# A change to a kernel

A Trainium2 kernel in raw Bass. Each change is traced through the code before it is run; then its result is given, and at the end why.

## The inputs

From the reference program:

~~~python
kernel_name = 'mk_adaln_d1_jaxref_r8_2682d9'
_drawn_inputs = setup_inputs
def setup_inputs(seed: int=0):
    np.random.seed(seed)
    _w = jnp.asarray
    def _L0_attn_setup():
        import jax, jax.numpy as jnp
        import numpy as np
        DIM_IN, DIM_K, DIM_V, NH = (128, 128, 128, 16)
        DK, DV = (DIM_K // NH, DIM_V // NH)
        key = jax.random.key(seed)
        kx, kq, kk, kv = jax.random.split(key, 4)
        x = jax.random.normal(kx, (4, 256, DIM_IN), dtype=jnp.float32)
        Wq = jax.random.normal(kq, (DIM_K, DIM_IN), dtype=jnp.float32) / np.sqrt(DIM_IN)
        Wk = jax.random.normal(kk, (DK, DIM_IN), dtype=jnp.float32) / np.sqrt(DIM_IN)
        Wv = jax.random.normal(kv, (DV, DIM_IN), dtype=jnp.float32) / np.sqrt(DIM_IN)
        return {'x': x, 'Wq': Wq, 'Wk': Wk, 'Wv': Wv}
    _L0_attn_in = _L0_attn_setup()
    def _L0_ffn_setup():
        import jax, jax.numpy as jnp
        import numpy as np
        TOP_K = 2
        key = jax.random.key(seed)
        ks = jax.random.split(key, 6)
        B, T, H, E, F = (2, 256, 128, 8, 512)
        s = 0.02
        return {'hidden_states': jax.random.normal(ks[0], (B, T, H), dtype=jnp.float32), 'router_w': jax.random.normal(ks[1], (E, H), dtype=jnp.float32) * s, 'w1': jax.random.normal(ks[2], (E, F, H), dtype=jnp.float32) * s, 'b1': jax.random.normal(ks[3], (E, F), dtype=jnp.float32) * s, 'w2': jax.random.normal(ks[4], (E, H, F), dtype=jnp.float32) * s, 'b2': jax.random.normal(ks[5], (E, H), dtype=jnp.float32) * s}
    _L0_ffn_in = _L0_ffn_setup()
    _L0_c = _w((lambda *s: np.random.randn(*s).astype(np.float32) * 0.05)(8, 128))
    _L0_wmod = _w((lambda *s: np.random.randn(*s).astype(np.float32) * 0.05)(128, 6 * 128) * 128 ** (-0.5))
    _d = {'L0_attn_x': _L0_attn_in['x'], 'L0_attn_Wq': _L0_attn_in['Wq'], 'L0_attn_Wk': _L0_attn_in['Wk'], 'L0_attn_Wv': _L0_attn_in['Wv'], 'L0_ffn_router_w': _L0_ffn_in['router_w'], 'L0_ffn_w1': _L0_ffn_in['w1'], 'L0_ffn_b1': _L0_ffn_in['b1'], 'L0_ffn_w2': _L0_ffn_in['w2'], 'L0_ffn_b2': _L0_ffn_in['b2'], 'L0_c': _L0_c, 'L0_wmod': _L0_wmod}
    _x0 = _d['L0_attn_x']
    _d['L0_attn_x'] = jax.random.normal(jax.random.fold_in(jax.random.key(seed), 1), (8, 512, 128), dtype=_x0.dtype)
    del _x0
    return _d
def setup_inputs(seed=0):
    import zlib
    import numpy as np
    out = dict(_drawn_inputs(seed))
    spreads = {}
    factors = {'L0_ffn_router_w': 6.366,
     'L0_ffn_w1': 6.052,
     'L0_ffn_b1': 8.0,
     'L0_ffn_w2': 5.951,
     'L0_ffn_b2': 8.0}
    for name, (base, spread) in spreads.items():
        noise = np.random.default_rng([zlib.crc32(name.encode()), seed]).standard_normal(out[name].shape)
        drawn = base * np.exp(spread * noise) if base else spread * noise
        out[name] = jnp.asarray(drawn.astype(out[name].dtype))
    for name, factor in factors.items():
        out[name] = (out[name] * factor).astype(out[name].dtype)
    return out
~~~

## The kernel

This version passes the check below. Parts that the changes do not touch are left out, as marked.

~~~python
import concourse.bass as bass
from concourse import mybir
from contextlib import ExitStack
FP32 = mybir.dt.float32
BF16 = mybir.dt.bfloat16
I32 = mybir.dt.int32
ALU = mybir.AluOpType
ACT = mybir.ActivationFunctionType
AX = mybir.AxisListType
B, S, D = 8, 512, 128
NH, DK = 16, 8
T = S // 128
NT = B * T
E, F = 8, 512
FC = F // 128
TS = 128
NST = (2 * B * S + E * (TS - 1)) // TS
ROWS = NST * TS // 128
G = 4
NG = NH // G
SCALE = DK ** -0.5
EPS = 1e-5
QUAD = 32
MT = 8
CONSTS = 4 * 128 + E + NT + MT + 1
# ... lines 26 to 39 stand in the diff
    def __init__(self, eng, sem, at=0, passed=None):
        self.eng, self.sem, self.at, self.passed = eng, sem, at, passed
    def link(self, ins):
        ins.then_inc(self.sem, 1)
        self.at = self.at + 1
        self.eng.wait_ge(self.sem, START + self.at)
        if self.passed:
            self.eng.sem_inc(self.passed, 1)
def split_in_three(own, whole, rest, part):
    own.link(own.eng.tensor_copy(part[0], whole))
# ... lines 50 to 58 stand in the diff
    turns = (count - most) // depth
    with eng.Fori(0, turns) as i:
        for step in range(depth):
            for stage, ahead in stages:
                stage(i * depth + (step + ahead), (step + ahead) % depth)
    for t in range(depth * turns, count):
        for stage, ahead in stages:
            if t + ahead < count:
                stage(t + ahead, (t + ahead) % depth)
def adaln_block(nc, x, wq_t, wk_t, wv_t, router_t, w1_t, b1_t, w2_t, b2, c_t, wmod, constants, shift_rows, out):
# ... lines 69 to 75 left out
    with ctx:
        def sb(name, shape, dt=FP32):
            return ctx.enter_context(nc.sbuf_tensor(name, shape, dt))
        semaphores = {name: ctx.enter_context(nc.semaphore(name)) for name in (SEMAPHORES + FROM_ZERO).split()}
        sem = semaphores.get
        X = sb("X", [128, NT, D])
        consts = sb("consts", [128, CONSTS])
        ident, before, ones = (consts[:, 128 * n:128 * (n + 1)] for n in range(3))
# ... lines 84 to 100 left out
        mod_row = sb("mod_row", [128, B, 4, D])
        GA, SB, CB, GB = range(4)
        eps = sb("eps", [128, 1])
        zero = sb("zero", [128, 1])
        ps = ctx.enter_context(nc.psum_tensor("ps", [128, 8 * 512], FP32))
        def bank(n, count=1):
            return ps[:, 512 * n:512 * (n + count)]
# ... lines 108 to 110 left out
        ln_stats = sb("ln_stats", [128, NT, 6])
        XC = 4
        LOADED = 4 * 16
        c_loaded, loaded, experts_loaded = sem("c_loaded"), sem("loaded"), sem("experts_loaded")
        x_arrived = [sem(f"x_arrived{c}") for c in range(XC)]
        passed, dve_own, silu_exp, silu_done = sem("passed"), sem("dve_own"), sem("silu_exp"), sem("silu_done")
        mod_own, diag_done = sem("mod_own"), sem("diag_done")
        mod_out = sem("mod_out")
        batch_loaded = [sem(f"batch_loaded{p}") for p in (0, 1)]
        col_done, row_done, row_out = sem("col_done"), sem("row_done"), sem("row_out")
        const_set, op_set, rows_loaded = sem("const_set"), sem("op_set"), sem("rows_loaded")
        stat_own, var_done, std_done = sem("stat_own"), sem("var_done"), sem("std_done")
        LOADS = 3 + 3 + 1
        def load_operands(eng, b, p):
            for blk in range(3):
                at = QUAD * blk
                eng.dma_start(Q[p][at:at + 3 * DK, :, :].rearrange("p h t -> p (h t)"),
                              q_parts[bass.ds(b, 1), blk, :, :, :].rearrange("a d h t -> d (a h t)").partition_broadcast(3)
                              ).then_inc(batch_loaded[p], 16)
                eng.dma_start(K[p][at:at + 3 * DK, :, :], k_parts[bass.ds(b, 1), :, :].rearrange("a p t -> p a t")
                              .to_broadcast([3 * DK, 2, S])).then_inc(batch_loaded[p], 16)
            eng.dma_start(V[p][:].rearrange("p t c -> p (t c)"),
# ... lines 133 to 150 stand in the diff
                    eng.sem_inc(sem(name), START)
            @block.sync
            def _(eng):
                eng.dma_start(cT[:], c_t).then_inc(c_loaded, 16)
                eng.dma_start(wm[:], wmod).then_inc(c_loaded, 16)
                eng.dma_start(consts[:], constants).then_inc(loaded, 16)
                eng.dma_start(wq[:], wq_t).then_inc(loaded, 16)
                eng.dma_start(wk[:], wk_t).then_inc(loaded, 16)
                eng.dma_start(wv[:], wv_t).then_inc(loaded, 16)
            @block.scalar
            def _(eng):
                rows = x.rearrange("b (t p) d -> p (b t) d", p=128)
                for c, arrived in enumerate(x_arrived):
                    these = slice(c * NT // XC, (c + 1) * NT // XC)
                    eng.dma_start(X[:, these, :], rows[:, these, :]).then_inc(arrived, 16)
# ... lines 166 to 174 left out
        ln_mean, ln_rstd, ln_tmp = (sb(n, [128, NT]) for n in ("ln_mean", "ln_rstd", "ln_tmp"))
        diag = sb("diag", [D, B, 4, D])
        with nc.Block() as block:
# ... lines 178 to 204 left out
            def _(eng):
                own = Chain(eng, dve_own)
                eng.memset(eps[:], EPS).then_inc(const_set, 1)
                eng.memset(zero[:], 0.0).then_inc(const_set, 1)
                eng.wait_ge(silu_exp, START + 1)
# ... lines 210 to 212 left out
                eng.sem_inc(silu_done, 1)
                for c, arrived in enumerate(x_arrived):
                    eng.wait_ge(arrived, START + 16)
                    for n in range(c * NT // XC, (c + 1) * NT // XC):
                        eng.bn_stats(ln_stats[:, n, :], X[:, n, :]).then_inc(stat_own, 1)
                eng.wait_ge(mod_out, START + 1)
                own = Chain(eng, mod_own)
                scales, gates = mod_T[:, 1:5:3, :], mod_T[:, 2:6:3, :]
                own.link(eng.tensor_scalar(scales, scales, 1.0, None, ALU.add))
                own.link(eng.tensor_scalar(sign[:], gates, 0.0, 2.0, ALU.is_ge, ALU.mult))
                own.link(eng.tensor_scalar(sign[:], sign[:], -1.0, None, ALU.add))
                own.link(eng.tensor_tensor(gates, gates, sign[:], ALU.mult))
# ... lines 225 to 231 stand in the diff
            def _(eng):
                eng.wait_ge(c_loaded, START + 32)
                eng.wait_ge(silu_done, START + 1)
                for k in range(6):
                    ins = eng.matmul(bank(7)[:, k * B:(k + 1) * B], wm[:, D * k:D * (k + 1)], siluT[:], start=True, stop=True)
                ins.then_inc(col_done, 1)
# ... lines 238 to 240 left out
        stored = [sem(f"stored{n}") for n in range(SETS)]
        STORES = 3 * 16
        with ExitStack() as c1:
            def sb1(name, shape, dt=FP32):
                return c1.enter_context(nc.sbuf_tensor(name, shape, dt))
            xn = [sb1(f"xn{p}", [128, T, D]) for p in (0, 1)]
            hT = [sb1(f"hT{p}", [D, S]) for p in (0, 1)]
            rest = [sb1(f"rest{p}", [D, 2, S]) for p in (0, 1)]
            xn_done, xT_done, hT_done, proj_done, hi_done, rest_done, mid_done, lo_done, v_set, v_copied = (
                sem(n) for n in ("xn_done", "xT_done", "hT_done", "proj_done", "hi_done", "rest_done", "mid_done", "lo_done", "v_set", "v_copied"))
            def projected(p, n):
                return bank(4 * p + 1 + n)[0:(D, DK)[n], :]
            with nc.Block() as block:
                @block.vector
                def _(eng):
# ... lines 256 to 261 left out
                    def normalize(b, k):
                        p = k % 2
                        eng.wait_ge(xT_done, START + b - 1)
                        for t in range(T):
                            eng.tensor_scalar(xn[p][:, t, :], one(X, b * T + t), ln_mean[:, bass.ds(b * T + t, 1)],
                                              ln_rstd[:, bass.ds(b * T + t, 1)], ALU.subtract, ALU.mult).then_inc(xn_done, 1)
# ... lines 268 to 279 left out
                def _(eng):
                    def modulate(b, k):
                        p = k % 2
                        eng.wait_ge(xT_done, START + b + 1)
                        eng.wait_ge(proj_done, START + b - 1)
                        nc.scalar.activation(hT[p][:], bank(4 * p), ACT.Identity, bias=mod_T[:, 0, bass.ds(b, 1)],
                                             scale=mod_T[:, 1, bass.ds(b, 1)]).then_inc(hT_done, 1)
# ... lines 287 to 334 left out
                def _(eng):
# ... lines 336 to 346 left out
                    eng.wait_ge(op_set, START + 5)
                    for b in (0, 1):
                        eng.wait_ge(stored[b], START + STORES)
                        load_operands(eng, b, b)
                    with eng.Fori(1, B // SETS) as i:
# ... lines 352 to 357 stand in the diff
            P = [sb2(f"P{p}", [128, G, S]) for p in (0, 1)]
            neg_max = [sb2(f"neg_max{p}", [128, G * T]) for p in (0, 1)]
            neg_max_T = [sb2(f"neg_max_T{p}", [G * T, 128]) for p in (0, 1)]
            max_rest = [sb2(f"max_rest{p}", [G * T, 128]) for p in (0, 1)]
# ... lines 362 to 368 stand in the diff
            X1_OPS = T + 1
            GP = 2 * NG
            ring_full, ring_used, score_done, exp_done, pv_done, att_out, recip_done = (
                sem(n) for n in ("ring_full", "ring_used", "score_done", "exp_done", "pv_done", "att_out", "recip_done"))
            max_split, x1_own = sem("max_split"), sem("x1_own")
            shift_loaded = [sem(f"shift_loaded{p}") for p in (0, 1)]
# ... lines 375 to 388 left out
            def ring_place(i, last, *unit):
                n = ring_units(last).index(unit)
                return i * TURN + (FIRST + n), bank(4 + n % RING)
# ... lines 392 to 396 left out
            with nc.Block() as block:
                @block.sync
                def _(eng):
                    def shift(n_split, m):
# ... lines 401 to 422 left out
                def _(eng):
# ... lines 424 to 455 left out
                    def turn(i, last):
# ... lines 457 to 476 left out
                        values(i, GP - 1, T - 1, range(G))
                        back(ring_place(i, last, "sums turned", GP - 1), i, GP - 1)
                    eng.wait_ge(batch_loaded[0], START + 16 * LOADS)
                    def modulation_row(b):
                        eng.wait_ge(row_out, START + b - 3)
# ... lines 482 to 489 stand in the diff
                    eng.wait_ge(row_out, START + B)
                    with eng.Fori(0, B // 2 - 1) as i:
                        turn(i, False)
                    turn(B // 2 - 1, True)
                @block.scalar
                def _(eng):
                    def out_of_bank(i, m):
                        eng.wait_ge(pv_done, START + i * (GP * T) + (m + 1) * T)
                        nc.scalar.copy(att_u[m % 2][:], bank(7)).then_inc(att_out, 1)
                    def turn(i):
                        for m in range(GP):
                            for s in range(T):
                                eng.wait_ge(pv_done, START + i * (GP * T) + m * T + s - 1)
                                for u in range(2):
                                    eng.wait_ge(score_done, START + i * (GP * T * 2) + (m * T + s) * 2 + u + 1)
                                    nc.scalar.activation(P[s % 2][:, 2 * u:2 * u + 2, :],
                                                         bank(2 * u, 2).rearrange("p (j t) -> p j t", j=2),
                                                         ACT.Exp, bias=zero[:], scale=SCALE).then_inc(exp_done, 1)
# ... lines 508 to 519 stand in the diff
                        eng.wait_ge(ring_full, START + place[0] + 1)
                        eng.tensor_reduce(neg_max[m % 2][:, j * T + s:j * T + s + 1], place[1], AX.X, ALU.max,
                                          negate=True).then_inc(ring_used, 1)
                    def take_turned(place, n, m):
                        eng.wait_ge(ring_full, START + place[0] + 1)
                        eng.wait_ge(max_split, START + (n - 1) * 4)
                        eng.tensor_copy(neg_max_T[m % 2][:], place[1][0:G * T, 0:128]).then_inc(ring_used, 1)
                    def normalize(place, i, m):
                        p, g = m // NG, m % NG
                        sums = place[1].rearrange("p (t j c) -> p t j c", t=T, j=G)
                        eng.wait_ge(ring_full, START + place[0] + 1)
                        eng.reciprocal(recip[m % 2][:], sums[:, :, :, DK]).then_inc(recip_done, 1)
                        eng.wait_ge(recip_done, START + i * GP + m + 1)
                        if g == 0:
                            eng.wait_ge(x1_own, START + (i * 2 + p - 1) * X1_OPS)
                        eng.tensor_tensor(att[p][:, :, g * G * DK:(g + 1) * G * DK].rearrange("p t (j d) -> p t j d", j=G),
                                          sums[:, :, :, 0:DK],
                                          recip[m % 2][:, :, :, None].to_broadcast([128, T, G, DK]), ALU.mult).then_inc(ring_used, 1)
                    def turn(i, last):
                        for m in range(GP):
                            for s in range(T):
                                for j in range(G):
                                    if not (last and m >= GP - 2):
                                        take_maximum(ring_place(i, last, "maximum", m + 2, s, j), m + 2, s, j)
                                    if s == 0 and j == 1 and not (last and m == GP - 1):
                                        take_turned(ring_place(i, last, "maxima turned", m + 1), i * GP + m + 1, m + 1)
                                    if s == 2 and j == 1 and m > 0:
                                        normalize(ring_place(i, last, "sums turned", m - 1), i, m - 1)
# ... lines 548 to 554 stand in the diff
                            take_maximum(start_place("maximum", m, n // G, n % G), m, n // G, n % G)
                        if m == 0:
                            take_turned(start_place("maxima turned", 0), 0, 0)
# ... lines 558 to 563 stand in the diff
                        p = m % 2
                        own = Chain(eng, max_split, n * 4, passed)
                        eng.wait_ge(ring_used, START + place[0] + 1)
                        eng.wait_ge(shift_loaded[p], START + (n - p) * 24)
                        eng.sem_inc(passed, 1)
                        split_in_three(own, neg_max_T[p][:], max_rest[p][:], [max_parts[p][:, part, :] for part in range(3)])
                    def add(place, i, p):
                        b = i * 2 + p
                        own = Chain(eng, x1_own, b * X1_OPS)
                        eng.wait_ge(ring_used, START + place[0] + 1)
                        for t in range(T):
                            ga = mod_row[:, bass.ds(b, 1), GA, :].rearrange("p a d -> p (a d)")
                            eng.tensor_tensor(gated[:, t, :], att[p][:, t, :], ga, ALU.mult).then_inc(x1_own, 1)
                        eng.wait_ge(x1_own, START + b * X1_OPS + T)
                        x1 = X[:, bass.ds(b * T, T), :]
                        eng.tensor_tensor(x1, x1, gated[:], ALU.add).then_inc(x1_own, 1)
                        eng.wait_ge(x1_own, START + (b + 1) * X1_OPS)
                    def turn(i, last):
                        for m in range(GP):
                            if not (last and m == GP - 1):
# ... lines 584 to 590 stand in the diff
                        turn(i, False)
                    turn(B // 2 - 1, True)
        logits = sb("logits", [128, NT, E])
        hn = [sb(f"hn{p}", [128, T, D]) for p in (0, 1)]
# ... lines 595 to 618 stand in the diff
                        eng.tensor_tensor(xn[p][:], xn[p][:], cb, ALU.mult).then_inc(cb_done, 1)
                    def turned(b, p):
                        eng.wait_ge(h2T_done, START + b + 1)
                        eng.wait_ge(route_done, START + b - 1)
                        eng.tensor_copy(hT[p][:], bank(4 * p)).then_inc(h2T_out, 1)
                    def out_of_bank(b, p):
# ... lines 625 to 633 stand in the diff
                        eng.wait_ge(h2T_done, START + b - 1)
                        eng.wait_ge(h_stored[p], START + (b - p) * 8)
                        eng.tensor_tensor(hn[p][:], xn[p][:], sbias, ALU.add).then_inc(xn_used, 1)
                    pipeline(eng, B, [(batch, 0)])
                @block.sync
                def _(eng):
                    def batch(b, p):
                        eng.wait_ge(xn_used, START + b + 1)
                        eng.dma_start(h_rows[bass.ds(b * S, S), :].rearrange("(t p) d -> p t d", p=128), hn[p][:]).then_inc(h_stored[p], 16)
                    pipeline(eng, B, [(batch, 0)])
                @block.scalar
                def _(eng):
                    def normalize(b, p):
# ... lines 647 to 663 stand in the diff
                        eng.wait_ge(xn_used, START + b + 1)
                        eng.wait_ge(h2T_out, START + b - 1)
                        for t in range(T):
                            ins = eng.transpose(bank(4 * p)[:, 128 * t:128 * (t + 1)], hn[p][:, t, :], ident)
                        ins.then_inc(h2T_done, 1)
                    def route(b, p):
                        eng.wait_ge(h2T_out, START + b + 1)
                        eng.wait_ge(lT_out, START + b - 1)
# ... lines 672 to 674 left out
                        ins.then_inc(route_done, 1)
                    def back(b, p):
                        eng.wait_ge(lT_out, START + b + 1)
                        eng.wait_ge(logit_out, START + b - 1)
                        eng.transpose(bank(4 * p + 2)[:, 0:128], lT[p][:], ident).then_inc(logit_done, 1)
# ... lines 680 to 684 left out
        with ExitStack() as c4:
            def sb4(name, shape, dt=FP32):
                return c4.enter_context(nc.sbuf_tensor(name, shape, dt))
            best = sb4("best", [128, 2, NT])
            hot = sb4("hot", [128, 2, NT, E])
            masked = sb4("masked", [128, NT, E])
# ... lines 691 to 699 stand in the diff
            tiles = sb4("tiles", [128, E])
            tiles_to = sb4("tiles_to", [128, E])
            base = sb4("base", [128, E])
            beyond = sb4("beyond", [1, NST, E])
            expert_f = sb4("expert_f", [1, NST])
# ... lines 705 to 713 left out
            marks_made, tiled, numbered, marks_used = sem("marks_made"), sem("tiled"), sem("numbered"), sem("marks_used")
# ... lines 715 to 718 left out
            top_own, gap_done, share_done, ranks_done = (sem(n) for n in ("top_own", "gap_done", "share_done", "ranks_done"))
            def over_experts(a):
                return a[:, :, None].to_broadcast([128, NT, E])
            def over_tiles(a):
                return a[:, None, :].to_broadcast([128, NT, E])
            with nc.Block() as block:
# ... lines 725 to 742 stand in the diff
                    own.link(eng.tensor_scalar(gap[:], share[:], 1.0, None, ALU.add))
# ... lines 744 to 759 stand in the diff
                        own.link(eng.tensor_tensor(masked[:], hot[:, n, :, :], work[:], ALU.mult))
                        own.link(eng.tensor_reduce(place[:, :, n], masked[:], AX.X, ALU.add))
                    own.link(eng.tensor_copy(place_i[:], place[:]))
                    own.link(eng.tensor_scalar(place_i[:], place_i[:], 7, None, ALU.logical_shift_right))
                    own.link(eng.tensor_copy(high[:], place_i[:]))
                    own.link(eng.scalar_tensor_tensor(place[:], high[:], -128.0, place[:], ALU.mult, ALU.add))
                    def marks(u, p):
                        eng.wait_ge(tiled, START + (u - 1) * (MT // 2))
                        eng.wait_ge(numbered, START + u - 1)
                        eng.tensor_tensor(is_high[p][:], line[:, None, 0:ROWS].to_broadcast([128, MT, ROWS]),
                                          choices(high_part, u).to_broadcast([128, MT, ROWS]), ALU.is_equal).then_inc(marks_made, 1)
                        eng.wait_ge(marks_used, START + u - 1)
                        eng.tensor_tensor(is_low[p][:], line[:, None, :].to_broadcast([128, MT, 128]),
                                          choices(low_part, u).to_broadcast([128, MT, 128]), ALU.is_equal).then_inc(marks_made, 1)
# ... lines 774 to 781 left out
                    sums = bank(2)[:, 0:2 * ROWS].rearrange("p (a k) -> p a k", a=2)
# ... lines 783 to 791 left out
                def _(eng):
                    nc.scalar.preload_act_table(ACT.Exp)
                    eng.wait_ge(gap_done, START + 1)
                    nc.scalar.activation(share[:], gap[:], ACT.Exp, bias=zero[:]).then_inc(share_done, 1)
                    def tiles_of(u, p):
                        eng.wait_ge(marks_made, START + u * 2 + 1)
                        eng.wait_ge(marks_used, START + u - 1)
                        for q in range(MT // 2):
                            nc.scalar.activation(by_high[p][:, 2 * q:2 * q + 2, 0, :], is_high[p][:, 2 * q:2 * q + 2, :], ACT.Copy,
                                                 scale=tile_after[:, bass.ds(u * (MT // 2) + q, 1)]).then_inc(tiled, 1)
# ... lines 802 to 808 stand in the diff
                    def add_marks(u, p, first=False, final=False):
                        eng.wait_ge(marks_made, START + (u + 1) * 2)
                        eng.wait_ge(tiled, START + (u + 1) * (MT // 2))
                        eng.wait_ge(numbered, START + u + 1)
                        for k in range(MT):
                            ins = eng.matmul(bank(2)[:, 0:2 * ROWS], is_low[p][:, k, :], by_high[p][:, k, :, :].rearrange("p a k -> p (a k)"),
                                             start=first and k == 0, stop=final and k == MT - 1)
                        ins.then_inc(marks_used, 1)
# ... lines 817 to 831 left out
        with ExitStack() as c5:
# ... lines 833 to 844 left out
            from_ready, w_copied, xsT_done, xsT_out, up_done, gelu_done, down_done, y_out = (
                sem(n) for n in ("from_ready", "w_copied", "xsT_done", "xsT_out", "up_done", "gelu_done", "down_done", "y_out"))
            def expert_of(eng, t):
                return eng.value_load(tile_expert[0:1, bass.ds(t, 1)], min_val=0, max_val=E - 1)
            with nc.Block() as block:
# ... lines 850 to 889 left out
                def _(eng):
                    def gelu(t, p):
                        eng.wait_ge(down_done, START + t - DEPTH + 1)
                        eng.wait_ge(up_done, START + t + 1)
                        for c in range(FC):
                            nc.scalar.activation(hid[p][:, c, :], bank(p)[:, TS * c:TS * (c + 1)], ACT.Gelu,
                                                 bias=w1_now[p][:, F + c:F + c + 1]).then_inc(gelu_done, 1)
# ... lines 897 to 921 left out
        with ExitStack() as c6:
# ... lines 923 to 928 left out
            first_done, mix_own, sum_done = sem("first_done"), sem("mix_own"), sem("sum_done")
# ... lines 930 to 932 left out
            with nc.Block() as block:
# ... lines 934 to 946 left out
                def _(eng):
                    def batch(b, p):
                        eng.wait_ge(y_loaded[p], START + (b - p + DEPTH) * (16 // DEPTH))
                        eng.wait_ge(mix_own, START + (b - DEPTH + 1) * MIX_OPS)
                        for t in range(T):
                            nc.scalar.activation(first[p][:, t, :], y[p][:, t, 0, :], ACT.Copy,
                                                 scale=one(weight, b * T + t)[:, 0:1]).then_inc(first_done, 1)
# ... lines 954 to 967 left out
                def _(eng):
                    def add(b, p):
                        eng.wait_ge(mix_own, START + (b + 1) * MIX_OPS)
                        eng.tensor_tensor(res[p][:], res[p][:], X[:, bass.ds(b * T, T), :], ALU.add).then_inc(sum_done, 1)
# ... lines 972 to 1013 left out
~~~

## The check

Each version is built for the chip and then run in the instruction-level simulator with its race detector on. The run must end, and the outputs must be finite and agree with the reference within bounds. A version can fail by a data race, a semaphore race, a deadlock, NaN or inf, wrong values, a read of memory that it has not written, or a refusal by the build. The simulator fills memory that was never written with NaN and refuses most reads of bytes that still belong to an earlier tile.

## Change 1, to the kernel above

~~~diff
--- before.py
+++ after.py
@@ -26,14 +26,14 @@
 START = 64
 SEMAPHORES = """
     xn_done xT_done hT_done proj_done hi_done rest_done mid_done lo_done v_set v_copied ring_full ring_used
-    score_done exp_done pv_done att_out recip_done var2_done rstd2_own std2_done xn2_done cb_done xn_used h2T_done
-    h2T_out route_done lT_out logit_done logit_out top_own gap_done share_done ranks_done from_ready w_copied
-    xsT_done xsT_out up_done gelu_done down_done y_out x_arrived0 x_arrived1 x_arrived2 x_arrived3 batch_loaded0
-    batch_loaded1 stored0 stored1 stored2 stored3 shift_loaded0 shift_loaded1 h_stored0 h_stored1 y_loaded0
-    y_loaded1 y_loaded2 y_loaded3 out_stored0 out_stored1 out_stored2 out_stored3 c_loaded loaded experts_loaded
-    passed dve_own silu_exp silu_done mod_own diag_done mod_out col_done row_done row_out const_set op_set
-    rows_loaded stat_own var_done std_done max_split x1_own marks_made tiled numbered marks_used first_done mix_own
-    sum_done
+    score_done exp_done pv_done att_out recip_done xn2_done cb_done xn_used h2T_done h2T_out route_done lT_out
+    logit_done logit_out top_own gap_done share_done ranks_done from_ready w_copied xsT_done xsT_out up_done
+    gelu_done down_done y_out x_arrived0 x_arrived1 x_arrived2 x_arrived3 batch_loaded0 batch_loaded1 stored0
+    stored1 stored2 stored3 shift_loaded0 shift_loaded1 h_stored0 h_stored1 y_loaded0 y_loaded1 y_loaded2 y_loaded3
+    out_stored0 out_stored1 out_stored2 out_stored3 c_loaded loaded experts_loaded passed dve_own silu_exp silu_done
+    mod_own diag_done mod_out col_done row_done row_out const_set op_set rows_loaded stat_own var_done std_done
+    var2_done std2_done rstd2_own max_split x1_own last_own seg_set marks_made tiled numbered marks_used first_done
+    mix_own sum_done
 """
 FROM_ZERO = "gathered0 gathered1 gathered2 gathered3 scattered0 scattered1 scattered2 scattered3"
 class Chain:
@@ -50,9 +50,9 @@
     own.link(own.eng.tensor_tensor(rest, whole, part[0], ALU.subtract))
     own.link(own.eng.tensor_copy(part[1], rest))
     own.link(own.eng.tensor_tensor(part[2], rest, part[1], ALU.subtract))
-def pipeline(eng, count, stages, depth=2):
+def pipeline(eng, count, stages, depth=2, lead=True):
     most = max(ahead for _, ahead in stages)
-    for t in range(-most, 0):
+    for t in range(-most if lead else 0, 0):
         for stage, ahead in stages:
             if 0 <= t + ahead < count:
                 stage(t + ahead, (t + ahead) % depth)
@@ -133,18 +133,19 @@
                           v_cols[bass.ds(b, 1), :, :].rearrange("a p c -> (a p) c")).then_inc(batch_loaded[p], 16)
         def one(tensor, n):
             return tensor[:, bass.ds(n, 1), :].rearrange("p a d -> p (a d)")
-        def row_stats(eng, stats, b):
+        def row_stats(eng, b):
             for t in range(T):
-                eng.bn_stats(one(stats, b * T + t), one(X, b * T + t)).then_inc(stat_own, 1)
-        def variances(own, stats, mean, var, tmp):
-            even, odd = stats[:, :, 1], stats[:, :, 4]
-            own.link(own.eng.tensor_tensor(tmp[:], even, odd, ALU.subtract))
-            own.link(own.eng.tensor_tensor(mean[:], even, odd, ALU.add))
-            own.link(own.eng.tensor_scalar(mean[:], mean[:], 0.5, None, ALU.mult))
-            own.link(own.eng.tensor_tensor(tmp[:], tmp[:], tmp[:], ALU.mult))
-            own.link(own.eng.tensor_tensor(var[:], stats[:, :, 2], stats[:, :, 5], ALU.add))
-            own.link(own.eng.tensor_scalar(var[:], var[:], 1.0 / D, None, ALU.mult))
-            own.link(own.eng.scalar_tensor_tensor(var[:], tmp[:], 0.25, var[:], ALU.mult, ALU.add))
+                eng.bn_stats(one(ln_stats, b * T + t), one(X, b * T + t)).then_inc(stat_own, 1)
+        def variances(own, tiles, mean, var):
+            even, odd = ln_stats[:, tiles, 1], ln_stats[:, tiles, 4]
+            mean, var, tmp = mean[:, tiles], var[:, tiles], ln_tmp[:, tiles]
+            own.link(own.eng.tensor_tensor(tmp, even, odd, ALU.subtract))
+            own.link(own.eng.tensor_tensor(mean, even, odd, ALU.add))
+            own.link(own.eng.tensor_scalar(mean, mean, 0.5, None, ALU.mult))
+            own.link(own.eng.tensor_tensor(tmp, tmp, tmp, ALU.mult))
+            own.link(own.eng.tensor_tensor(var, ln_stats[:, tiles, 2], ln_stats[:, tiles, 5], ALU.add))
+            own.link(own.eng.tensor_scalar(var, var, 1.0 / D, None, ALU.mult))
+            own.link(own.eng.scalar_tensor_tensor(var, tmp, 0.25, var, ALU.mult, ALU.add))
         with nc.Block() as block:
             def start(eng, k, of):
                 for name in SEMAPHORES.split()[k::of]:
@@ -225,7 +226,7 @@
                 own.link(eng.tensor_scalar(gates, gates, 0.25, None, ALU.max))
                 own.link(eng.tensor_tensor(gates, gates, sign[:], ALU.mult))
                 eng.wait_ge(stat_own, START + NT)
-                variances(Chain(eng, var_done), ln_stats, ln_mean, ln_rstd, ln_tmp)
+                variances(Chain(eng, var_done), slice(0, NT), ln_mean, ln_rstd)
                 eng.wait_ge(std_done, START + 1)
                 eng.reciprocal(ln_rstd[:], ln_rstd[:]).then_inc(var_done, 1)
             @block.tensor
@@ -352,6 +353,14 @@
                         for k in range(SETS):
                             store(i * SETS + k, k)
                     eng.wait_ge(rows_loaded, START + 7 * 16)
+        mean2, rstd2, shift2 = (sb(n, [128, NT]) for n in ("mean2", "rstd2", "shift2"))
+        zeros, segments = sb("zeros", [128, E]), sb("segments", [128, E, NT])
+        EARLY, LATE = slice(0, (B - 1) * T), slice((B - 1) * T, NT)
+        var2_done, std2_done, rstd2_own = sem("var2_done"), sem("std2_done"), sem("rstd2_own")
+        def scale_and_shift(own, tiles):
+            own.link(own.eng.reciprocal(rstd2[:, tiles], rstd2[:, tiles]))
+            own.link(own.eng.scalar_tensor_tensor(shift2[:, tiles], mean2[:, tiles], -1.0, rstd2[:, tiles], ALU.mult, ALU.mult))
+        att = [sb(f"att{p}", [128, T, D]) for p in (0, 1)]
         with ExitStack() as c2:
             def sb2(name, shape, dt=FP32):
                 return c2.enter_context(nc.sbuf_tensor(name, shape, dt))
@@ -362,7 +371,6 @@
             max_parts = [sb2(f"max_parts{p}", [G * T, 3, 128], BF16) for p in (0, 1)]
             att_u = [sb2(f"att_u{p}", [128, S]) for p in (0, 1)]
             recip = [sb2(f"recip{p}", [128, T, G]) for p in (0, 1)]
-            att = [sb2(f"att{p}", [128, T, D]) for p in (0, 1)]
             gated = sb2("gated", [128, T, D])
             RING = 3
             FIRST = 2 * G * T + 1
@@ -482,8 +490,9 @@
                         eng.matmul(bank(b % 4), ones, diag[:, b, :, :].rearrange("p k d -> p (k d)"), start=True, stop=True).then_inc(row_done, 1)
                     for m in (0, 1):
                         for n in range(G * T):
-                            if n % G == 2:
-                                modulation_row(m * (B // 2) + n // G)
+                            b = m * (G * T) + n - 8
+                            if b >= 0 and b % 3 == 0 and b // 3 < B:
+                                modulation_row(b // 3)
                             maximum(start_place("maximum", m, n // G, n % G), m, n // G, n % G)
                         if m == 0:
                             turn_maxima(start_place("maxima turned", 0), 0, 0)
@@ -508,12 +517,14 @@
                                     if s == 0 and u == 0 and m > 0:
                                         out_of_bank(i, m - 1)
                         out_of_bank(i, GP - 1)
+                    nc.scalar.preload_act_table(ACT.Exp)
                     for b in range(B):
                         eng.wait_ge(row_done, START + b + 1)
                         nc.scalar.copy(mod_row[:, b, :, :].rearrange("p k d -> p (k d)"), bank(b % 4)).then_inc(row_out, 1)
-                    nc.scalar.preload_act_table(ACT.Exp)
                     with eng.Fori(0, B // 2) as i:
                         turn(i)
+                    eng.wait_ge(var2_done, START + 7)
+                    nc.scalar.activation(rstd2[:, EARLY], rstd2[:, EARLY], ACT.Sqrt, bias=eps[:]).then_inc(std2_done, 1)
                 @block.vector
                 def _(eng):
                     def take_maximum(place, m, s, j):
@@ -548,7 +559,9 @@
                             if last and m == GP - 2:
                                 eng.wait_ge(x1_own, START + (B - 1) * X1_OPS)
                                 with eng.Fori(0, B - 1) as b:
-                                    row_stats(eng, ln_stats, b)
+                                    row_stats(eng, b)
+                                eng.wait_ge(stat_own, START + NT + (B - 1) * T)
+                                variances(Chain(eng, var2_done), EARLY, mean2, rstd2)
                         normalize(ring_place(i, last, "sums turned", GP - 1), i, GP - 1)
                     for m in (0, 1):
                         for n in range(G * T):
@@ -558,6 +571,8 @@
                     with eng.Fori(0, B // 2 - 1) as i:
                         turn(i, False)
                     turn(B // 2 - 1, True)
+                    eng.wait_ge(std2_done, START + 1)
+                    scale_and_shift(Chain(eng, rstd2_own), EARLY)
                 @block.gpsimd
                 def _(eng):
                     def split(place, n, m):
@@ -584,7 +599,8 @@
                                 split(ring_place(i, last, "maxima turned", m + 1), i * GP + m + 1, m + 1)
                             if m == NG:
                                 add(ring_place(i, last, "sums turned", NG - 1), i, 0)
-                        add(ring_place(i, last, "sums turned", GP - 1), i, 1)
+                        if not last:
+                            add(ring_place(i, last, "sums turned", GP - 1), i, 1)
                     split(start_place("maxima turned", 0), 0, 0)
                     eng.wait_ge(row_out, START + B)
                     with eng.Fori(0, B // 2 - 1) as i:
@@ -595,24 +611,24 @@
         with ExitStack() as c3:
             def sb3(name, shape, dt=FP32):
                 return c3.enter_context(nc.sbuf_tensor(name, shape, dt))
-            mean, rstd, tmp, shift = (sb3(n, [128, NT]) for n in ("r_mean", "r_rstd", "r_tmp", "r_shift"))
             xn = [sb3(f"r_xn{p}", [128, T, D]) for p in (0, 1)]
             hT = [sb3(f"r_hT{p}", [D, S]) for p in (0, 1)]
             lT = [sb3(f"r_lT{p}", [128, 128]) for p in (0, 1)]
-            var2_done, rstd2_own, std2_done, xn2_done, cb_done, xn_used, h2T_done, h2T_out, route_done, lT_out, logit_done, logit_out = (
-                sem(n) for n in ("var2_done", "rstd2_own", "std2_done", "xn2_done", "cb_done", "xn_used", "h2T_done", "h2T_out",
+            xn2_done, cb_done, xn_used, h2T_done, h2T_out, route_done, lT_out, logit_done, logit_out = (
+                sem(n) for n in ("xn2_done", "cb_done", "xn_used", "h2T_done", "h2T_out",
                                  "route_done", "lT_out", "logit_done", "logit_out"))
+            last_own, seg_set = sem("last_own"), sem("seg_set")
             h_stored = [sem(f"h_stored{p}") for p in (0, 1)]
             with nc.Block() as block:
                 @block.vector
                 def _(eng):
-                    row_stats(eng, ln_stats, B - 1)
+                    last, own = X[:, LATE, :], Chain(eng, last_own)
+                    ga = mod_row[:, B - 1, None, GA, :].to_broadcast([128, T, D])
+                    own.link(eng.tensor_tensor(att[(B - 1) % 2][:], att[(B - 1) % 2][:], ga, ALU.mult))
+                    own.link(eng.tensor_tensor(last, last, att[(B - 1) % 2][:], ALU.add))
+                    row_stats(eng, B - 1)
                     eng.wait_ge(stat_own, START + 2 * NT)
-                    variances(Chain(eng, var2_done), ln_stats, mean, rstd, tmp)
-                    eng.wait_ge(std2_done, START + 1)
-                    own = Chain(eng, rstd2_own)
-                    own.link(eng.reciprocal(rstd[:], rstd[:]))
-                    own.link(eng.scalar_tensor_tensor(shift[:], mean[:], -1.0, rstd[:], ALU.mult, ALU.mult))
+                    variances(Chain(eng, var2_done, 7), LATE, mean2, rstd2)
                     def modulate(b, p):
                         eng.wait_ge(xn2_done, START + (b + 1) * T)
                         cb = mod_row[:, bass.ds(b, 1), CB, :].to_broadcast([128, T, D])
@@ -625,9 +641,18 @@
                         eng.wait_ge(logit_done, START + b + 1)
                         eng.tensor_copy(logits[:, bass.ds(b * T, T), :],
                                         bank(4 * p + 2)[:, 0:T * QUAD].rearrange("p (t e) -> p t e", t=T)[:, :, 0:E]).then_inc(logit_out, 1)
-                    pipeline(eng, B, [(modulate, 3), (turned, 2), (out_of_bank, 0)])
+                    modulate(0, 0)
+                    modulate(1, 1)
+                    eng.wait_ge(std2_done, START + 2)
+                    scale_and_shift(Chain(eng, rstd2_own, 2), LATE)
+                    modulate(2, 0)
+                    pipeline(eng, B, [(modulate, 3), (turned, 2), (out_of_bank, 0)], lead=False)
                 @block.gpsimd
                 def _(eng):
+                    eng.memset(zeros[:], 0.0).then_inc(seg_set, 1)
+                    eng.memset(segments[:], 1.0).then_inc(seg_set, 1)
+                    eng.wait_ge(seg_set, START + 2)
+                    eng.memset(segments[:, :, 0], 0.0).then_inc(seg_set, 1)
                     def batch(b, p):
                         sbias = mod_row[:, bass.ds(b, 1), SB, :].to_broadcast([128, T, D])
                         eng.wait_ge(cb_done, START + b + 1)
@@ -647,17 +672,22 @@
                         eng.wait_ge(xn_used, START + b - 1)
                         for t in range(T):
                             n = b * T + t
-                            nc.scalar.activation(xn[p][:, t, :], one(X, n), ACT.Identity, bias=shift[:, bass.ds(n, 1)],
-                                                 scale=rstd[:, bass.ds(n, 1)]).then_inc(xn2_done, 1)
+                            nc.scalar.activation(xn[p][:, t, :], one(X, n), ACT.Identity, bias=shift2[:, bass.ds(n, 1)],
+                                                 scale=rstd2[:, bass.ds(n, 1)]).then_inc(xn2_done, 1)
                     def routed(b, p):
                         eng.wait_ge(route_done, START + b + 1)
                         eng.wait_ge(logit_done, START + b - 1)
                         nc.scalar.copy(lT[p][:], bank(4 * p + 1)[:, 0:128]).then_inc(lT_out, 1)
                     nc.scalar.preload_act_table(ACT.Sqrt)
-                    eng.wait_ge(var2_done, START + 7)
-                    nc.scalar.activation(rstd[:], rstd[:], ACT.Sqrt, bias=eps[:]).then_inc(std2_done, 1)
-                    eng.wait_ge(rstd2_own, START + 2)
-                    pipeline(eng, B, [(normalize, 4), (routed, 1)])
+                    normalize(0, 0)
+                    normalize(1, 1)
+                    eng.wait_ge(var2_done, START + 14)
+                    nc.scalar.activation(rstd2[:, LATE], rstd2[:, LATE], ACT.Sqrt, bias=eps[:]).then_inc(std2_done, 1)
+                    normalize(2, 0)
+                    normalize(3, 1)
+                    eng.wait_ge(rstd2_own, START + 4)
+                    routed(0, 0)
+                    pipeline(eng, B, [(normalize, 4), (routed, 1)], lead=False)
                 @block.tensor
                 def _(eng):
                     def turn_rows(b, p):
@@ -691,9 +721,7 @@
             work = sb4("work", [128, NT, E])
             index = sb4("index", [128, NT])
             chosen = sb4("chosen", [128, NT, E])
-            total = sb4("total", [128, NT, E])
-            zeros = sb4("zeros", [128, NT])
-            low = sb4("low", [128, NT, E])
+            total, upto = sb4("total", [128, E, NT]), sb4("upto", [128, E, NT])
             gap = sb4("gap", [128, NT])
             share = sb4("share", [128, NT])
             counts_i = sb4("counts_i", [128, E], I32)
@@ -725,18 +753,15 @@
                 @block.vector
                 def _(eng):
                     own = Chain(eng, top_own)
-                    own.link(eng.memset(zeros[:], 0.0))
-                    own.link(eng.memset(low[:], -3.0e38))
-                    own.link(eng.tensor_copy(masked[:], logits[:]))
                     for n in range(2):
-                        hot_n, best_n = hot[:, n, :, :], best[:, n, :]
-                        own.link(eng.tensor_reduce(best_n, masked[:], AX.X, ALU.max))
-                        own.link(eng.tensor_tensor(work[:], masked[:], over_experts(best_n), ALU.is_equal))
+                        hot_n, best_n, left = hot[:, n, :, :], best[:, n, :], (logits, masked)[n]
+                        own.link(eng.tensor_reduce(best_n, left[:], AX.X, ALU.max))
+                        own.link(eng.tensor_tensor(work[:], left[:], over_experts(best_n), ALU.is_equal))
                         own.link(eng.tensor_tensor(work[:], work[:], over_tiles(to_end), ALU.mult))
                         own.link(eng.tensor_reduce(index[:], work[:], AX.X, ALU.min))
                         own.link(eng.tensor_tensor(hot_n, over_tiles(to_end), over_experts(index[:]), ALU.is_equal))
                         if n == 0:
-                            own.link(eng.copy_predicated(masked[:], hot_n.bitcast(I32), low[:]))
+                            own.link(eng.scalar_tensor_tensor(masked[:], hot_n, -3.0e38, logits[:], ALU.mult, ALU.add))
                     eng.tensor_tensor(gap[:], best[:, 1, :], best[:, 0, :], ALU.subtract).then_inc(gap_done, 1)
                     own.link(eng.tensor_tensor(chosen[:], hot[:, 0, :, :], hot[:, 1, :, :], ALU.add))
                     eng.wait_ge(share_done, START + 1)
@@ -744,16 +769,16 @@
                     own.link(eng.reciprocal(weight[:, :, 0], gap[:]))
                     own.link(eng.tensor_tensor(weight[:, :, 1], weight[:, :, 0], share[:], ALU.mult))
                     eng.wait_ge(ranks_done, START + 2)
-                    own.link(eng.tensor_copy(total[:], bank(1)[:, 0:NT * E].rearrange("p (n e) -> p n e", e=E)))
-                    for e in range(E):
-                        own.link(eng.tensor_tensor_scan(work[:, :, e], total[:, :, e], zeros[:], 0.0, ALU.add, ALU.add))
-                    own.link(eng.tensor_scalar(counts_i[:], work[:, NT - 1, :], float(TS - 1), None, ALU.add))
+                    own.link(eng.tensor_copy(total[:], bank(1)[:, 0:NT * E].rearrange("p (n e) -> p e n", e=E)))
+                    own.link(eng.tensor_tensor_scan(*(a[:].rearrange("p e n -> p (e n)") for a in (upto, segments, total)), 0.0,
+                                                    ALU.mult, ALU.add))
+                    own.link(eng.tensor_scalar(counts_i[:], upto[:, :, NT - 1], float(TS - 1), None, ALU.add))
                     own.link(eng.tensor_scalar(counts_i[:], counts_i[:], TS.bit_length() - 1, None, ALU.logical_shift_right))
                     own.link(eng.tensor_copy(tiles[:], counts_i[:]))
-                    own.link(eng.tensor_tensor_scan(tiles_to[:], tiles[:], zeros[:, 0:E], 0.0, ALU.add, ALU.add))
+                    own.link(eng.tensor_tensor_scan(tiles_to[:], tiles[:], zeros[:], 0.0, ALU.add, ALU.add))
                     own.link(eng.tensor_tensor(base[:], tiles_to[:], tiles[:], ALU.subtract))
                     own.link(eng.tensor_scalar(base[:], base[:], float(TS), None, ALU.mult))
-                    own.link(eng.tensor_tensor(work[:], work[:], total[:], ALU.subtract))
+                    own.link(eng.tensor_tensor(work[:], upto[:].rearrange("p e n -> p n e"), total[:].rearrange("p e n -> p n e"), ALU.subtract))
                     own.link(eng.tensor_tensor(work[:], work[:], bank(0)[:, 0:NT * E].rearrange("p (n e) -> p n e", e=E), ALU.add))
                     own.link(eng.tensor_tensor(work[:], work[:], over_tiles(base[:]), ALU.add))
                     for n in range(2):
@@ -802,7 +827,7 @@
                     pipeline(eng, MARKS, [(tiles_of, 0)])
                 @block.tensor
                 def _(eng):
-                    eng.wait_ge(top_own, START + 3 + 5 + 1 + 5 + 1)
+                    eng.wait_ge(top_own, START + 5 + 1 + 5 + 1)
                     flat = chosen[:].rearrange("p n e -> p (n e)")
                     eng.matmul(bank(0)[:, 0:NT * E], before, flat, start=True, stop=True).then_inc(ranks_done, 1)
                     eng.matmul(bank(1)[:, 0:NT * E], ones, flat, start=True, stop=True).then_inc(ranks_done, 1)
~~~

### Trace

1. The diff, hunk by hunk.
 - SEMAPHORES: reordered; `last_own` and `seg_set` added.
 - `pipeline`: `lead=True`; with False the negative trips are skipped.
 - `row_stats` and `variances`: fixed to `ln_stats` and `ln_tmp`, with a tile slice.
 - First `variances` call: `slice(0, NT)`.
 - New outer tensors `mean2`, `rstd2`, `shift2`, `zeros`, `segments`; `att` moves out of c2; `scale_and_shift`.
 - PE start-up: `modulation_row` spread over maxima, banks 0-3.
 - ScalarE attention: Exp preload moved up; early Sqrt at the end.
 - VectorE attention: early variances, `scale_and_shift(EARLY)`.
 - GpSimd attention: last `add` dropped.
 - c3 VectorE: last add, late variances, peeled `modulate`. c3 GpSimd: `zeros`, `segments`. c3 ScalarE: peeled `normalize` and `routed`.
 - c4: no `masked` copy, no `low`, one segmented scan, PE wait constant.

2. Semaphore names. Is each used name in the list? `var2_done std2_done rstd2_own last_own seg_set` all appear, so each gets START=64 from the start block. Two names are added to an already large set. Counting the new list by line: 17+15+12+9+9+8+13+13+2 is roughly 100, plus 8 FROM_ZERO. That is far below the 256 of a NeuronCore. Closed.

3. `modulation_row` spacing. For m=0, b = n-8, n=0..15: b=0,3,6 at n=8,11,14 give rows 0,1,2. For m=1, b=n+8: 9 (n=1), 12 (n=4), 15 (n=7), 18 (n=10), 21 (n=13) give rows 3..7. All eight occur once, in order. Row b waits `row_out >= START + b - 3`, which matches four banks (`bank(b % 4)`): row 4 needs one copy out.
 Could this deadlock with the ring? ScalarE copies row b upon `row_done`, waiting on nothing else; its preload is first. PE therefore proceeds. `diag` readiness rests on omitted lines; row 0 previously came at n=2, now later, so the ordering is only relaxed. `split` on GpSimd comes before `wait_ge(row_out, START + B)` and needs `turn_maxima` for m=0, which follows n=15 of m=0; no cycle. PE after the loop waits `row_out` START+8. Banks 0-3 are used by scores only in `turn`. The ring uses `bank(4 + n % RING)`, 4..6. Closed.

4. ScalarE Exp preload. It sits before copies instead of after. Copy appears in every set as filler per the Trainium skill page on ScalarE activation LUTs, so no set switch. The Sqrt after the turns gets its load from the compiler; c3 preloads Sqrt again. c4 preloads Exp. Closed.

5. Early statistics. In the last turn, m == GP-2: VectorE waits `x1_own >= START + (B-1)*X1_OPS` = 7*5 = 35. GpSimd adds b=0..6: three full turns give six adds; the last turn adds b=6 at `m == NG`, giving seven. 7*5=35 met. The add for b=6 waits the ring place of "sums turned", NG-1, which VectorE normalizes at m=NG (s==2), before GP-2. GpSimd's order: at m=4 the `split` for m+1=5 comes, then the add. VectorE is at m=6 by then or waits; GpSimd's split at m=4 depends on `take_turned` m=4, passed. Closed as no cycle.
 `row_stats` b=0..6 through a Fori: 28 increments; `stat_own` was START+32, now START+60. The wait is START + NT + (B-1)*T = 64+32+28. Good. `ln_stats` is rewritten: earlier readers were the first `variances`, complete through the chain. `ln_stats` 0..27 are written. `mean2[:, EARLY]`, `rstd2[:, EARLY]`, `ln_tmp[:, EARLY]` are written by 7 links: `var2_done` 71. Within `variances`, each first write precedes a read: tmp, mean, var. Is the Chain's START offset right? `at=0`, and it waits START+at. Yes. No `passed` argument there.

6. Early Sqrt. ScalarE waits `var2_done >= START+7`, after all turns. Its last turn needs PE and VectorE progress: VectorE does `variances` inside turn m=6 without awaiting ScalarE's Sqrt, and awaits `std2_done` only after `turn`. ScalarE finishes its turn needing `pv_done` and score work; `out_of_bank(i, GP-1)` needs PE. VectorE's final `normalize` comes after. No cycle. `std2_done` 65; then `scale_and_shift(EARLY)` does two links, `rstd2_own` 66. `eps` was memset with `const_set`; an earlier Sqrt used it. The later LATE variances increment `var2_done` after the Block, `Chain(eng, var2_done, 7)`: 72..78. START+14 = 78. Matches. One engine increments it, in order. `std2_done` START+2 for LATE. `rstd2_own` Chain at 2 → 68 = START+4. Matches.

7. Dropped last add. PE and the ring: did GpSimd's `add` increment something the others await? `add` increments only `x1_own`; 35 is its final value now. Who awaits x1_own beyond? `normalize(place, i, m)` at g==0: `(i*2+p-1)*X1_OPS`, maximum with i=3, p=1: 6*5=30. Met. Later waits elsewhere on 40? Lines 588-592 removed nothing of that kind, and the old c3 VectorE had none shown; the Block end synchronised. The final add into `res` at 971 waits on `mix_own` only. Closed on printed lines.
 `passed` counts: `split` uses it, `add` does not. Closed.

8. c3 last add. `att[1]` was written by VectorE in c2's Block; now `att` lives outside c2, so its slot survives c2's exit and c3's tensors do not overlay it. Was the final `normalize` complete? The Block boundary lies between. `ga = mod_row[:, B-1, None, GA, :]`: mod_row is [128, B, 4, D]; integer, None, integer, slice gives [128,1,D], broadcast to [128,T,D]. The `add` used the same `ga` per t. The None form also occurs in `a[:, :, None]` and `line[:, None, 0:ROWS]`, though not after an integer index. Mixed with integers, `recip[...][:, :, :, None]` differs, but numpy-like order is clear. `X[:, LATE, :]` is [128, 4, 128] tiles 28..31. Chain `last_own` orders write to read: att at 65, X at 66, waited before `bn_stats`. Is `row_stats` with `b` a Python int, `bass.ds(7*4+t,1)`, fine? The old line called it the same way. `stat_own` then START+60+4 = START+64 = START+2*NT. Matches.
 In-place `att*ga`: same start, so no partial overlap. Operands all start at partition 0, so no two-quadrant hazard.

9. c3 ScalarE against VectorE. ScalarE: `normalize(0,0)`, `normalize(1,1)` read `rstd2`, `shift2` EARLY, written in the earlier Block. `normalize(b)` waits `xn_used >= START+b-1`: b=0: 63, b=1: 64, satisfied. Then waits `var2_done` 78: VectorE reaches it without ScalarE. Sqrt LATE → `std2_done` 66. `normalize(2,0)` needs `xn_used` 65: from GpSimd batch 0, needing `cb_done` 65, from VectorE `modulate(0,0)`, which needs `xn2_done` 64+4. VectorE does `modulate(0)`, `modulate(1)` (xn2_done 72, given by normalize 1), then `std2_done` START+2. Given before normalize 2. Good. `normalize(3,1)` needs xn_used 66, from modulate 1. Good. Then `rstd2_own` START+4: VectorE after std2_done. Good. `routed(0,0)` needs `route_done` 65: PE turn of rows 0 needs `xn_used` 65, then `h2T_done`; VectorE `turned(0,0)` must copy. Where does VectorE call it? In the original lead trips with most=3: t=-3 modulate 0; t=-2 modulate 1; t=-2: turned index t+2=0!

10. Lead trips on VectorE, stages modulate 3, turned 2, out_of_bank 0. t=-3: modulate(0). t=-2: modulate(1), turned(0). t=-1: modulate(2), turned(1). t=0: modulate(3), turned(2), out(0). The new code calls `modulate(0,0)`, `modulate(1,1)`, `modulate(2,0)` and then starts at t=0 with `lead=False`, whose trip calls modulate(3), turned(2), out(0). `turned(0)` and `turned(1)` appear nowhere in the printed peel. Question: does something else perform them? `pipeline` with lead False uses `range(0, 0)`, empty; the Fori covers t=0.. : `stage(i*depth + (step+ahead))`, so `turned` first has b=2. So the h2T copies of batches 0 and 1 are skipped.

11. Follow it. PE `route(0)` waits `h2T_out >= START+1` = 65. `h2T_out` is incremented only by `turned`. VectorE: modulate(2,0) needs `xn2_done` 76, given. modulate(3) at t=0 needs 80, given by `normalize(3,1)`. Then `turned(2,0)` waits `h2T_done >= START+3` = 67. PE `turn_rows(2)` waits `h2T_out >= START+1`, so it waits for one `turned`. `h2T_done` reaches at most 66 (turn_rows 0 and 1, waits 63 and 64). VectorE stands at 67, PE stands at 65 in route(0) or turn_rows(2): neither moves. ScalarE stands in `routed(0,0)` on `route_done` 65.

12. Correction check on step 11: is the ScalarE peel itself complete? Stages (normalize 4, routed 1), t=-4..-1: normalize 0,1,2,3, and routed(0) at t=-1. The peel matches. VectorE's does not. The hunk that shows the `modulate` lines is contiguous, `modulate(0, 0)` to the `pipeline` line, so nothing is hidden there.

13. Remaining places, briefly. `zeros`, `segments` are memset with `seg_set` waited before the overlapping third memset, then the Block end. c4: `top_own` counts 5+1+5+1 = 12 as links 5, 1, 5, `chosen`. `masked` = hot*-3e38 + logits is fine in fp32. The scan multiplies by `segments` (0 at n=0) and adds `total`, restarting per expert. The c4 parts come after the stall.

14. Forecast: a certain hang in the router Block on every schedule, since `turned` for batches 0 and 1 is never issued; no race or wrong value is met earlier in the printed lines.

Verdict before the run: it deadlocks (chance of passing: 4 in 100).

### Result

The version deadlocked.

~~~text
DeadlockException: Deadlock detected!
simulate(): machine quiescent with 5 timeline(s) still parked — deadlock:
  Core 0: PE waits for DVE, DVE waits for PE.
  The program has branches, so an instruction said to be still to come may never run.
  Core 0: PE is stuck at I-5347 (EventSemaphore, just before kernel.py:703): h2T_out (Sem121) is 64 and must be >= 65. DVE I-4993 (TensorCopy, kernel.py:639) would add 1, but comes 1 instruction after I-4991, where DVE is stuck; 3 more instructions would add to it.
  Core 0: DVE is stuck at I-4991 (RegisterAlu, just before kernel.py:639): h2T_done (Sem120) is 66 and must be >= 67. PE I-5368 (Matmult, kernel.py:697) would add 1, but comes 12 instructions after I-5347, where PE is stuck; 1 more instruction would add to it.
  Core 0: ACT is stuck at I-5170 (EventSemaphore, just before kernel.py:680): route_done (Sem122) is 64 and must be >= 65. PE I-5351 (Matmult, kernel.py:703) would add 1, but comes 4 instructions after I-5347, where PE is stuck; 3 more instructions would add to it.
  Core 0: PL is stuck at I-5074 (RegisterAlu, just before kernel.py:661): cb_done (Sem118) is 68 and must be >= 69. DVE I-4976 (TensorTensor, kernel.py:635) adds 1 on each pass of its loop, and DVE is stuck in that loop at I-4991; 2 more instructions would add to it.
  Core 0: SP is stuck at I-7629 (FusedRegOps, just before kernel.py:667): xn_used (Sem119) is 68 and must be >= 69. PL I-5081 (TensorTensor, kernel.py:661) adds 1 on each pass of its loop, and PL is stuck in that loop at I-5074; 1 more instruction would add to it.
~~~

## Trying a fix

Steps 10 and 11 found this fault. At line 703 PE holds `h2T_out` 64 against 65; at line 639 DVE holds `h2T_done` 66 against 67. The repair must supply `turned(0, 0)` and `turned(1, 1)` in VectorE's peel, at their old places in the lead trips.

~~~diff
--- before.py
+++ after.py
@@ -644,7 +644,9 @@
                     modulate(0, 0)
                     modulate(1, 1)
+                    turned(0, 0)
                     eng.wait_ge(std2_done, START + 2)
                     scale_and_shift(Chain(eng, rstd2_own, 2), LATE)
                     modulate(2, 0)
+                    turned(1, 1)
                     pipeline(eng, B, [(modulate, 3), (turned, 2), (out_of_bank, 0)], lead=False)
                 @block.gpsimd
~~~

The two copies raise `h2T_out` to 66, so `route(0)` and the turning of batch 2 can start. `turned(0, 0)` needs only `modulate(0, 0)`, GpSimd's batch 0 and PE's first turning, none of which waits on `scale_and_shift`, so no new cycle arises. The restored order is that of the old lead trips. What remains is a fault in the rewritten routing code behind the stall; its counts and scan order agree on the printed lines. Chance of passing: 89 in 100.

The patched version passed the check.

The patched version passed, so the two copies cure the fault and the rewritten routing code behind the stall held. It keeps every part of the change. It adds one order that is not needed: `turned(0, 0)` makes VectorE wait for PE's first transposes before the late `scale_and_shift`; the call could also stand after that. "needs only" leaves some out: `modulate(1, 1)` also comes first in program order, and the two `modulate` calls wait for ScalarE's `normalize(0, 0)` and `normalize(1, 1)`. None of these waits on the late `scale_and_shift`. It was not run on a chip.

## Why change 1 failed

The rule comes from the code: a wait must have enough increments that can still run. Before the change, the negative trips of `pipeline` protected these lines, because one stage list issued every stage for its first batches. With `lead=False` the hand-written peel alone has to do that. A chip would hang too (not run): the waits are part of the program, and the Trainium skill's page "Debugging Trainium Hangs" lists unsatisfiable semaphore waits as a cause.

The trace in hindsight. The forecast of the trace was right; steps 10 and 11 decided it. Step 2's count is false: "17+15+12+9+9+8+13+13+2" does not count the nine lines, which hold 12+12+11+10+11+11+12+12+2 = 93 names, 101 with the eight of `FROM_ZERO`; still below 256. Step 11 left open "route(0) or turn_rows(2)"; the message settles it as `route`, since the stop comes just before the matmul that raises `route_done`. Step 3's readiness of `diag` rested on left-out lines, and the pass of the patched version bears it out. Its "the ordering is only relaxed" is false for row 7, which moves from n=14 to n=13 of m=1; row 6 stays at n=10 and the other rows come later.

To carry over. When a software pipeline's lead trips are peeled by hand and the loop told to skip them, list every stage call that each negative trip made and find each one in the peel, on every engine. One missing call leaves its semaphore short for good.
